# A change to a kernel

A Trainium2 kernel in raw Bass. Each change is traced through the code before it is run; then its result is given, and at the end why.

## The inputs

From the reference program:

~~~python
kernel_name = 'mk_seq_postln_d1_jaxref_r8_ce12b5'
_drawn_inputs = setup_inputs
def setup_inputs(seed: int=0):
    np.random.seed(seed)
    _w = jnp.asarray
    def _L0_attn_setup():
        import jax, jax.numpy as jnp
        import numpy as np
        LN_EPS = 1e-05
        DENOM_EPS = 1e-06
        NUM_HEADS = 16
        def _layer_norm(x, gamma, beta):
            mu = jnp.mean(x, axis=-1, keepdims=True)
            var = jnp.mean(jnp.square(x - mu), axis=-1, keepdims=True)
            return (x - mu) * jax.lax.rsqrt(var + LN_EPS) * gamma + beta
        key = jax.random.key(seed)
        k1, k2, k3 = jax.random.split(key, 3)
        B, L, D = (4, 512, 128)
        x = jax.random.normal(k1, (B, L, D), dtype=jnp.float32)
        gamma = jnp.ones((D,), dtype=jnp.float32)
        beta = jnp.zeros((D,), dtype=jnp.float32)
        Wqkv = jax.random.normal(k2, (D, 3 * D), dtype=jnp.float32) / np.sqrt(D)
        Wout = jax.random.normal(k3, (D, D), dtype=jnp.float32) / np.sqrt(D)
        return {'x': x, 'gamma': gamma, 'beta': beta, 'Wqkv': Wqkv, 'Wout': Wout}
    _L0_attn_in = _L0_attn_setup()
    def _L0_ffn_setup():
        import jax, jax.numpy as jnp
        import numpy as np
        B, S, D, E, F = (2, 256, 128, 14, 256)
        key = jax.random.key(seed)
        k = jax.random.split(key, 4)
        h = jax.random.normal(k[0], (B, S, D), dtype=jnp.float32)
        router_w = jax.random.normal(k[1], (D, E), dtype=jnp.float32) * 0.02
        w1 = jax.random.uniform(k[2], (E, D, F), dtype=jnp.float32, minval=-1.0, maxval=1.0) * float(np.sqrt(6.0 / D))
        w2 = jax.random.uniform(k[3], (E, F, D), dtype=jnp.float32, minval=-1.0, maxval=1.0) * float(np.sqrt(6.0 / F))
        b1 = jnp.zeros((E, F), dtype=jnp.float32)
        b2 = jnp.zeros((E, D), dtype=jnp.float32)
        return {'h': h, 'router_w': router_w, 'w1': w1, 'b1': b1, 'w2': w2, 'b2': b2}
    _L0_ffn_in = _L0_ffn_setup()
    _d = {'L0_attn_x': _L0_attn_in['x'], 'L0_attn_gamma': _L0_attn_in['gamma'], 'L0_attn_beta': _L0_attn_in['beta'], 'L0_attn_Wqkv': _L0_attn_in['Wqkv'], 'L0_attn_Wout': _L0_attn_in['Wout'], 'L0_ffn_router_w': _L0_ffn_in['router_w'], 'L0_ffn_w1': _L0_ffn_in['w1'], 'L0_ffn_b1': _L0_ffn_in['b1'], 'L0_ffn_w2': _L0_ffn_in['w2'], 'L0_ffn_b2': _L0_ffn_in['b2']}
    _x0 = _d['L0_attn_x']
    _d['L0_attn_x'] = jax.random.normal(jax.random.fold_in(jax.random.key(seed), 1), (2, 1024, 128), dtype=_x0.dtype)
    del _x0
    return _d
def setup_inputs(seed=0):
    import zlib
    import numpy as np
    out = dict(_drawn_inputs(seed))
    spreads = {'L0_attn_gamma': (1.0, 0.6),
     'L0_attn_beta': (0.0, 0.1),
     'L0_ffn_b1': (0.0, 0.784),
     'L0_ffn_b2': (0.0, 0.769)}
    factors = {}
    for name, (base, spread) in spreads.items():
        noise = np.random.default_rng([zlib.crc32(name.encode()), seed]).standard_normal(out[name].shape)
        drawn = base * np.exp(spread * noise) if base else spread * noise
        out[name] = jnp.asarray(drawn.astype(out[name].dtype))
    for name, factor in factors.items():
        out[name] = (out[name] * factor).astype(out[name].dtype)
    return out
~~~

## The kernel

This version passes the check below. Parts that the changes do not touch are left out, as marked.

~~~python
from contextlib import ExitStack
import concourse.bass as bass
from concourse import mybir
F32 = mybir.dt.float32
BF16 = mybir.dt.bfloat16
F16 = mybir.dt.float16
I32 = mybir.dt.int32
ALU = mybir.AluOpType
ACT = mybir.ActivationFunctionType
AX = mybir.AxisListType.X
P = 128
D = 128
H, HD = 16, 8
E, F = 14, 256
B, S = 2, 1024
NT = B * S // P
C = 4
NC = NT // C
CB = NC // B
JB = S // P
FC = F // P
# ... lines 22 to 25 left out
U = 4
NP = NT + E - 1
TE = NT + 1
DL = D + E
# ... lines 30 to 43 left out
def build(nc, x, gamma, beta, wqkv, wout, router_w, w1, b1, w2, b2, out):
    with ExitStack() as ctx:
        def sb(name, shape, dt=F32):
            return ctx.enter_context(nc.sbuf_tensor(name, shape, dt))
        def ps(name, shape):
            return ctx.enter_context(nc.psum_tensor(name, shape, F32))
        def sem(name):
            return ctx.enter_context(nc.semaphore(name))
        x1_rows = nc.dram_tensor("x1_rows", [B * S, ROW], F32, kind="Internal").ap()
        out_rows = out.rearrange("b s d -> (b s) d")
        ident = sb("ident", [P, P])
        before = sb("before", [P, P], BF16)
        ones = sb("ones", [P, P], BF16)
        head_mask = sb("head_mask", [P, H])
# ... lines 58 to 64 left out
        col_i = sb("col_i", [P, P], I32)
        col_no = sb("col_no", [P, P], BF16)
        token_i = sb("token_i", [P, NT], I32)
# ... lines 68 to 79 stand in the diff
        vec_cols = sb("vec_cols", [P, E * FC + 2])
        w1_sb = sb("w1_sb", [P, E, WB])
        w2_sb = sb("w2_sb", [P, E, FC, D])
# ... lines 83 to 86 left out
        x_sb = sb("x_sb", [P, NT, D])
        stats = sb("stats", [P, NT, 6])
        mv = sb("mv", [P, NT, 2])
        var2 = sb("var2", [P, NT])
# ... lines 91 to 104 stand in the diff
        q_t = sb("q_t", [P, NT, P])
# ... lines 106 to 113 stand in the diff
        qs_t = sb("qs_t", [P, NT, P])
        from_x = sb("from_x", [P, NT, E])
        lg = sb("lg", [P, NT, E])
# ... lines 117 to 154 left out
        ps_t = ps("ps_t", [P, C, P])
        ps_r = ps("ps_r", [P, C * P])
        ps_q = ps("ps_q", [P, C * P])
        ps_k = ps("ps_k", [P, C, 2 * P])
        ps_a = ps("ps_a", [P, 512])
        ps_o = ps("ps_o", [P, C, 2 * P])
        ps_vec = ps_a[:, 0:E * FC + 2]
# ... lines 162 to 177 stand in the diff
        ps_xt = [ps_t[:, 0, :], ps_r[:, 0:P]]
        ps_h = [ps_q[:, 0:FC * P].rearrange("p (c n) -> p c n", c=FC),
                ps_k[:, 2, 0:FC * P].rearrange("p (c n) -> p c n", c=FC)]
        ps_y = [ps_o[:, 0, 0:D], ps_o[:, 2, 0:D]]
        x_in = [sem(f"x_in{c}") for c in range(NC)]
        vec_in, wqkv_in, wout_in, rw_in = sem("vec_in"), sem("wqkv_in"), sem("wout_in"), sem("rw_in")
        w1_in, w2_in, b2_in, b2k_in = sem("w1_in"), sem("w2_in"), sem("b2_in"), sem("b2k_in")
        pool_c = sem("pool_c")
        filler_ok = sem("filler_ok")
        rc_ps, rc_ok = sem("rc_ps"), sem("rc_ok")
        wot_ps, wot_ok, wor_ps, wor_ok = sem("wot_ps"), sem("wot_ok"), sem("wor_ps"), sem("wor_ok")
        vec_ps, vec_ok, b1_ok = sem("vec_ps"), sem("vec_ok"), sem("b1_ok")
        consts_ok = sem("consts_ok")
        b2_s, b2_split, b2k_zero = sem("b2_s"), sem("b2_split"), sem("b2k_zero")
        eps_zero, eps_ok = sem("eps_zero"), sem("eps_ok")
        dve_s = sem("dve_s")
# ... lines 194 to 206 stand in the diff
        x1_ok = sem("x1_ok")
        chosen_ok, lower_ok = sem("chosen_ok"), sem("lower_ok")
        below_ok, eexp_ok = sem("below_ok"), sem("eexp_ok")
# ... lines 210 to 217 left out
        h_ps, hid_ok, y_ps, y_free = sem("h_ps"), sem("hid_ok"), sem("y_ps"), sem("y_free")
        y_ok, st3_ok, mv3_ok = sem("y_ok"), sem("st3_ok"), sem("mv3_ok")
        w1_cur_in = [sem(f"w1_cur_in{k}") for k in range(U)]
# ... lines 221 to 228 stand in the diff
                                                            skip_runtime_bounds_check_because=KNOWN)[1]
        def tile_of(j, e):
            return nc.s_assert_within(j - e[j], max(0, j - (E - 1)), min(j, NT - 1),
                                      skip_runtime_bounds_check_because=KNOWN)
        @block.sync
        def _(sp):
            def load_x(c):
                b, h = c // CB, c % CB
                src = x[b].rearrange("(p j) d -> p j d", j=JB)[:, C * h:C * h + C, :]
                sp.dma_start(x_sb[:, C * c:C * c + C, :], src).then_inc(x_in[c], 16)
            load_x(0)
            load_x(1)
# ... lines 241 to 246 stand in the diff
            sp.wait_ge(b2k_zero, 1)
            for i in range(3):
                sp.dma_start(b2_k[i:i + 1, :], b2_part[:, i, :]).then_inc(b2k_in, 16)
            def store_x1(c):
                b, h = c // CB, c % CB
                sp.wait_ge(x1_ok, C * c + C)
                sp.wait_ge(weight_ok, c // CB + 1)
                dst = x1_rows.rearrange("(b p j) d -> b p j d", b=B, j=JB)[b][:, C * h:C * h + C, :]
                sp.dma_start(dst, rows[:, C * c:C * c + C, :]).then_inc(x1_out, 16)
            def load_w1(j):
                if j >= U:
                    sp.wait_ge(hid_ok, 2 * (j - U) + 2)
# ... lines 259 to 262 left out
            sp.wait_ge(w1_in, 16)
            sp.wait_ge(b1_ok, 1)
            sp.wait_ge(steps_ok, 1)
# ... lines 266 to 270 left out
        def _(pool):
# ... lines 272 to 274 left out
            pool.wait_ge(pool_c, P_IDENT0)
            pool.affine_select(out=ident[:], in_=ident[:], compare_op=ALU.not_equal, fill=1.0, base=0,
                               pattern=[[-1, P]], channel_multiplier=1).then_inc(pool_c, 1)
            pool.wait_ge(pool_c, P_IDENT)
            pool.tensor_scalar(cen_r[:, 0:D], ident[:], -1.0 / D, None, ALU.add).then_inc(pool_c, 1)
            pool.memset(exponent[:], -0.5).then_inc(pool_c, 1)
            pool.memset(head_mask[:], 1.0).then_inc(pool_c, 1)
            pool.wait_ge(pool_c, P_HM0)
            pool.affine_select(out=head_mask[:], in_=head_mask[:], compare_op=ALU.is_ge, fill=0.0, base=0,
                               pattern=[[-HD, H]], channel_multiplier=1).then_inc(pool_c, 1)
            pool.wait_ge(pool_c, P_HM1)
            pool.affine_select(out=head_mask[:], in_=head_mask[:], compare_op=ALU.is_ge, fill=0.0, base=HD - 1,
                               pattern=[[HD, H]], channel_multiplier=-1).then_inc(pool_c, 1)
            pool.wait_ge(pool_c, P_HEAD)
            pool.tensor_copy(blocks[:], head_mask[:].unsqueeze(2).to_broadcast([P, H, HD])).then_inc(pool_c, 1)
            def power(out_, in_, done):
                pool.tensor_tensor(out_, in_, exponent[:, 0:in_.shape[1]], ALU.pow).then_inc(done, 1)
            def rstd_1(c):
                pool.wait_ge(ve_ok, c + 1)
# ... lines 294 to 304 stand in the diff
                pool.tensor_scalar(neg2m[:], mv[:, :, 0], -2.0, None, ALU.mult).then_inc(neg2m_ok, 1)
                pool.tensor_scalar(neg2m_s[:], mv[:, :, 0], -2.0 * ROOT_D, None, ALU.mult).then_inc(neg2m_ok, 1)
            def split_b2():
# ... lines 308 to 310 left out
                pool.tensor_tensor(b2_rest[:, 0, :], b2_rows[:], b2_part[:, 0, :], ALU.subtract).then_inc(b2_s, 1)
# ... lines 312 to 314 left out
                pool.tensor_tensor(b2_rest[:, 1, :], b2_rest[:, 0, :], b2_part[:, 1, :], ALU.subtract).then_inc(b2_s, 1)
# ... lines 316 to 318 left out
            def first_biases():
                pool.wait_ge(w1_in, 16)
                pool.wait_ge(vec_ok, 1)
                pool.tensor_copy(w1_sb[:, :, F:WB],
                                 vec_cols[:, 0:E * FC].rearrange("p (e c) -> p e c", c=FC)).then_inc(b1_ok, 1)
            def rstd_2(c):
                o = slice(C * c, C * c + C)
                pool.wait_ge(var2_ok, C * c + C)
                pool.tensor_scalar(ve2[:, o], var2[:, o], LN_EPS, None, ALU.add).then_inc(ve2_ok, 1)
                pool.wait_ge(ve2_ok, c + 1)
# ... lines 329 to 344 stand in the diff
                               pattern=[[1, P]], channel_multiplier=-1).then_inc(pool_c, 1)
            pool.iota(prio_i[:], pattern=[[-1, E]], base=E, channel_multiplier=0).then_inc(pool_c, 1)
            pool.iota(step_i[:], pattern=[[-1, E]], base=0, channel_multiplier=1).then_inc(pool_c, 1)
            pool.iota(slot_i[:], pattern=[[P, NT]], base=0, channel_multiplier=1).then_inc(pool_c, 1)
            pool.iota(col_i[:], pattern=[[1, P]], base=0, channel_multiplier=0).then_inc(pool_c, 1)
            for b in range(B):
                t = pool.iota(token_i[:, b * JB:(b + 1) * JB], pattern=[[1, JB]], base=b * S, channel_multiplier=JB)
            t.then_inc(pool_c, 1)
            split_b2()
            first_biases()
            for c in range(NC):
                rstd_2(c)
            last_token = pool.to_reg(B * S - 1)
            pool.wait_ge(x1_out, 16 * NC)
# ... lines 359 to 366 left out
            for j in range(NP + BEHIND):
# ... lines 368 to 371 left out
                for t in applied_at(j):
                    stored += 1
                    pool.wait_ge(y_ok, stored)
                    pool.indirect_dma_start(out_rows, bass.IndirectOffsetOnAxis(ap=source[:, t:t + 1], axis=0),
                                            res[:, t, :], None, bounds_check=last_token,
# ... lines 377 to 387 stand in the diff
                act.copy(vec_cols[:], ps_vec).then_inc(vec_ok, 1)
                act.wait_ge(vec_ok, 1)
# ... lines 390 to 414 stand in the diff
            def widen(c):
                o = slice(c * C * P, (c + 1) * C * P)
                act.wait_ge(rden_ok, c + 1)
                act.copy(q_exp[:, o].rearrange("p (a e) -> p a e", e=HD),
                         rden[:, C * c:C * c + C, :].rearrange("p i h -> p (i h)").unsqueeze(2)
                         .to_broadcast([P, C * H, HD])).then_inc(wide_ok, 1)
            def squares(c):
                act.wait_ge(pre_ok, c + 1)
                act.wait_ge(neg2m_ok, 2)
                for t in range(C * c, C * c + C):
                    act.activation(rows[:, t, 0:D], pre[:, t, :], ACT.Square, bias=neg2m_s[:, t:t + 1], scale=ROOT_D,
                                   accum_out=var2[:, t:t + 1]).then_inc(var2_ok, 1)
            def eexp(p):
                o = slice(PT * p, PT * p + PT)
                act.wait_ge(below_ok, p + 1)
                act.activation(e_exp[:, o, :], scaled[:, o, :], ACT.Exp).then_inc(eexp_ok, 1)
            def x1(c):
                act.wait_ge(shift2_ok, c + 1)
                for t in range(C * c, C * c + C):
                    act.activation(rows[:, t, 0:D], pre[:, t, :], ACT.Identity, bias=shift2[:, t:t + 1],
# ... lines 435 to 473 stand in the diff
            x1(3)
            def tile_t(t):
                act.wait_ge(px_ps, t + 1)
                act.copy(xs_t[:, t, :], ps_xt[t % 2]).then_inc(px_ok, 1)
            def gelu(j, k):
                act.wait_ge(h_ps, j + 1)
                for c in range(FC):
                    act.activation(hid[:, k, c, :], ps_h[j % 2][:, c, :], ACT.Gelu,
                                   bias=w1_cur[:, k, F + c:F + c + 1]).then_inc(hid_ok, 1)
            def apply(t):
                act.wait_ge(shift3_ok, group_of(t) + 1)
                act.activation(res[:, t, :], acc[:, t, 0:D], ACT.Identity, bias=shift3[:, t:t + 1],
                               scale=rstd3[:, t:t + 1]).then_inc(y_ok, 1)
# ... lines 487 to 498 left out
        def _(dve):
            links = [0]
            def link(ins):
                links[0] += 1
                ins.then_inc(dve_s, 1)
                dve.wait_ge(dve_s, links[0])
# ... lines 505 to 510 left out
            def constants():
                dve.wait_ge(pool_c, P_TOKENS)
                dve.tensor_copy(prio[:], prio_i[:]).then_inc(consts_ok, 1)
                dve.tensor_copy(slot_no[:], slot_i[:]).then_inc(consts_ok, 1)
                dve.tensor_copy(col_no[:], col_i[:]).then_inc(consts_ok, 1)
                dve.tensor_copy(token_no[:], token_i[:]).then_inc(consts_ok, 1)
                dve.tensor_scalar(far[:], step_i[:], float(NT - 1), float(4 * NT), ALU.is_ge,
                                  ALU.mult).then_inc(consts_ok, 1)
                dve.memset(after_b[:, :, E:E + 1], 0.0).then_inc(consts_ok, 1)
# ... lines 520 to 525 stand in the diff
                for row, part in EPS_PARTS:
                    dve.memset(eps_k[row:row + 1, :], part).then_inc(eps_ok, 1)
            def stats1(c):
                dve.wait_ge(x_in[c], 16)
                ts = range(C * c, C * c + C)
                for t in ts:
                    last = dve.bn_stats(stats[:, t, :], x_sb[:, t, :])
                link(last)
                for t in ts:
                    last = dve.bn_aggr(mv[:, t, :], stats[:, t, :])
                last.then_inc(mv_ok, 1)
                dve.wait_ge(mv_ok, c + 1)
                dve.tensor_scalar(ve[:, C * c:C * c + C], mv[:, C * c:C * c + C, 1], LN_EPS, None,
                                  ALU.add).then_inc(ve_ok, 1)
# ... lines 540 to 545 stand in the diff
            def elu_q(c):
                o = slice(c * C * P, (c + 1) * C * P)
                dve.wait_ge(q_act, 2 * c + 2)
                dve.scalar_tensor_tensor(out=q_t[:, C * c:C * c + C, :].rearrange("p i n -> p (i n)"), in0=q_exp[:, o],
                                         scalar=1.0, in1=q_pos[:, o], op0=ALU.min, op1=ALU.add).then_inc(q_ok, 1)
            def elu_k(c):
                o = slice(C * c, C * c + C)
                dve.wait_ge(k_act, 2 * c + 2)
                dve.scalar_tensor_tensor(out=k_sb[:, o, :], in0=k_exp[:, o, :], scalar=1.0, in1=k_pos[:, o, :],
# ... lines 555 to 575 stand in the diff
                dve.tensor_tensor(qs_t[:, o, :].rearrange("p i n -> p (i n)"), q_t[:, o, :].rearrange("p i n -> p (i n)"),
                                  r_of(c), ALU.mult).then_inc(qs_ok, 1)
            def attended(c):
                o = slice(C * c, C * c + C)
                dve.wait_ge(wo_ps, c + 1)
                dve.tensor_tensor(lg[:, o, :], ps_o[:, :, D:DL], from_x[:, o, :], ALU.add).then_inc(lg_ok, 1)
                dve.scalar_tensor_tensor(out=pre[:, o, :], in0=x_sb[:, o, :], scalar=2.0, in1=ps_o[:, :, 0:D],
                                         op0=ALU.mult, op1=ALU.add).then_inc(pre_ok, 1)
            def route(p):
                o = slice(PT * p, PT * p + PT)
                prio_b = prio[:].unsqueeze(1).to_broadcast([P, PT, E])
                top_b = top[:, o].unsqueeze(2).to_broadcast([P, PT, E])
                dve.wait_ge(lg_ok, CB * p + CB)
# ... lines 589 to 606 left out
            def place():
# ... lines 608 to 616 left out
                dve.tensor_tensor(ids[:], in_tile[:], token_no[:].unsqueeze(2).to_broadcast([P, NT, NT]),
                                  ALU.mult).then_inc(ids_ok, 1)
# ... lines 619 to 621 left out
            def steps():
                link(dve.tensor_copy(begin_i[:], ps_rank[:, NT, :]))
                link(dve.tensor_scalar(btile_i[:], begin_i[:], 7, None, ALU.logical_shift_right))
                link(dve.tensor_tensor(begun[:, 1:E], btile_i[:, 1:E], step_e[:, 1:E], ALU.is_le))
                dve.tensor_reduce(count[:], begun[:, 1:E], AX, ALU.add).then_inc(count_ok, 1)
# ... lines 627 to 629 left out
            def owned():
                link(dve.tensor_tensor(after_b[:, :, 0:E], begin_i[:].unsqueeze(1).to_broadcast([P, NT, E]),
                                       slot_no[:].unsqueeze(2).to_broadcast([P, NT, E]), ALU.is_le))
                link(dve.tensor_tensor(owner[:], after_b[:, :, 0:E], after_b[:, :, 1:E + 1], ALU.subtract))
# ... lines 634 to 670 stand in the diff
            attended(2)
            attended(3)
# ... lines 673 to 685 left out
            def weighted(t):
                dve.wait_ge(acc_in[t], 16)
                dve.tensor_scalar(share[:, t, :], owner[:, t, :], acc[:, t, D:D + 1], None,
                                  ALU.mult).then_inc(share_ok, 1)
            def add(j):
# ... lines 691 to 703 left out
            for j in range(NP + BEHIND):
# ... lines 705 to 718 left out
                for start, end in GROUPS:
                    if t == end - 1:
                        dve.wait_ge(mv3_ok, end)
                        dve.tensor_scalar(ve3[:, start:end], mv3[:, start:end, 1], LN_EPS, None,
                                          ALU.add).then_inc(ve3_ok, 1)
        @block.tensor
        def _(pe):
# ... lines 726 to 740 stand in the diff
                pe.wait_ge(rw_in, 16)
                mm(ps_rc, cen_r[:, 0:D], rw_sb[:]).then_inc(rc_ps, 1)
            def weights_turn():
# ... lines 744 to 809 stand in the diff
                for i in range(C):
                    last = pe.transpose(r_of(c)[:, i * P:i * P + P], q_exp[:, (C * c + i) * P:(C * c + i + 1) * P], ident[:])
                last.then_inc(rt_ps, 1)
            def attend(c):
                pe.wait_ge(qs_ok, c + 1)
                pe.wait_ge(m_ok, c // CB + 1)
                if c:
# ... lines 817 to 823 stand in the diff
            def ranks(p):
                pe.wait_ge(lower_ok, p + 1)
                pe.wait_ge(chosen_ok, p + 1)
# ... lines 827 to 833 stand in the diff
                        mm(ps_rank[:, t + 1:NT, :], ones[:], chosen[:, t:t + 1, :].to_broadcast([P, NT - 1 - t, E]),
                           False, False)
                mm(ps_rank[:, PT * p:PT * p + PT, :], before[:], chosen[:, PT * p:PT * p + PT, :],
                   False, p == NPAIR - 1).then_inc(rk_ps, 1)
            def invert():
                pe.wait_ge(ids_ok, 1)
                pe.wait_ge(m_ok, B)
                for t in range(NT):
                    pe.wait_ge(spot_ok, t + 1)
                    last = mm(ps_src, at_spot[:, t, :], ids[:, t, :], t == 0, t == NT - 1)
                last.then_inc(src_ps, 1)
            def keep_busy(bank, n):
                for i in range(n):
                    mm(bank, ones[:], nothing[:])
            idle_k = ps_k[:, 2, 0:240]
            idle_q = ps_q[:, 0:240]
            pe.wait_ge(filler_ok, 2)
            keep_busy(idle_k, 16)
# ... lines 852 to 896 stand in the diff
            keep_busy(idle_q, 10)
            ranks(1)
            keep_busy(idle_q, 14)
            invert()
            keep_busy(idle_q, 4)
            pe.wait_ge(count_ok, 1)
            pe.wait_ge(qs_ok, NC)
            mm(ps_row, count[:], ident[:, 0:32]).then_inc(row_ps, 1)
            def turn(t):
# ... lines 906 to 908 left out
                pe.transpose(ps_xt[t % 2], acc[:, t, 0:D], ident[:]).then_inc(px_ps, 1)
            def hidden(j):
# ... lines 911 to 913 left out
                for c in range(FC):
                    last = mm(ps_h[j % 2][:, c, :], w1_cur[:, j % U, c * P:(c + 1) * P], tile)
# ... lines 916 to 954 left out
~~~

## The check

Each version is built for the chip and then run in the instruction-level simulator with its race detector on. The run must end, and the outputs must be finite and agree with the reference within bounds. A version can fail by a data race, a semaphore race, a deadlock, NaN or inf, wrong values, a read of memory that it has not written, or a refusal by the build. The simulator fills memory that was never written with NaN and refuses most reads of bytes that still belong to an earlier tile. The race detector takes semaphore waits and drains, with what follows from them, as order. Queue order serves between TensorE's matmuls and transposes, except in the row-tile case below; on another engine it does not order a compute instruction's write after an earlier compute instruction's read, whatever the distance. It also counts as data races, when nothing orders them, two engines on one PSUM bank and 32-partition quadrant, reads included; two matmuls from different row tiles of one tiling mode into one bank and quadrant; and two Pool instructions in which different Q7 cores both read or both write the same 16 partitions, the cores being counted from each operand's start partition. A wait on an engine's compute instruction covers its earlier compute instructions. Most reads of SBUF or PSUM bytes last written under another tensor's name are refused, padding included.

## Change 1, to the kernel above

~~~diff
--- before.py
+++ after.py
@@ -68,12 +68,19 @@
         token_no = sb("token_no", [P, NT])
         wqkv_sb = sb("wqkv_sb", [P, 3 * D])
         cen_r = sb("cen_r", [P, DL])
+        wk_r = sb("wk_r", [P, DL])
+        wqv_g = sb("wqv_g", [P, 2, D])
+        bq = sb("bq", [P, 1])
+        bv = sb("bv", [1, D])
+        bk_high = sb("bk_high", [P, D], BF16)
+        bk_mid = sb("bk_mid", [P, D], BF16)
+        bk_rest = sb("bk_rest", [P, 2, D])
+        bk_k = sb("bk_k", [P, 2, DL], BF16)
         wo_r = sb("wo_r", [P, DL])
         wo_sb = sb("wo_sb", [P, D])
         wo_t = sb("wo_t", [P, D])
         rw_sb = sb("rw_sb", [P, E])
-        eps_k = sb("eps_k", [P, C * H], BF16)
-        one_col = sb("one_col", [P, 1])
+        eps_k = sb("eps_k", [P, C * P], BF16)
         blocks = sb("blocks", [P, H, HD])
         nothing = sb("nothing", [P, 240], BF16)
         vec_rows = sb("vec_rows", [E * FC + 2, P])
@@ -91,14 +98,14 @@
         ve2 = sb("ve2", [P, NT])
         ve = sb("ve", [P, NT])
         rstd = sb("rstd", [P, NT])
+        shift = sb("shift", [P, NT])
         neg2m = sb("neg2m", [P, NT])
         neg2m_s = sb("neg2m_s", [P, NT])
         rstd2 = sb("rstd2", [P, NT])
         shift2 = sb("shift2", [P, NT])
         exponent = sb("exponent", [P, C])
         std = sb("std", [P, NT])
-        xn = sb("xn", [P, NT, D])
-        xh_t = sb("xh_t", [P, NT, P])
+        xn = sb("xn", [P, NT, D + 1])
         xn_t = sb("xn_t", [P, NT, P])
         q_exp = sb("q_exp", [P, NT * P])
         q_pos = sb("q_pos", [P, NT * P])
@@ -106,8 +113,10 @@
         k_parts = sb("k_parts", [P, 2 * NT, D])
         k_exp, k_pos = k_parts[:, 0:NT, :], k_parts[:, NT:2 * NT, :]
         k_sb = sb("k_sb", [P, NT, D])
-        v_sb = sb("v_sb", [P, NT, D])
-        ks_h = sb("ks_h", [P, B, H])
+        a_sb = sb("a_sb", [P, B, D + 1])
+        at_sb = sb("at_sb", [P, B, D])
+        ks_row = sb("ks_row", [1, B, D])
+        ks_w = sb("ks_w", [P, B, D])
         kv_t = sb("kv_t", [P, B, D])
         m_sb = sb("m_sb", [P, B, DL])
         rden = sb("rden", [P, NT, H])
@@ -162,16 +171,15 @@
         ps_rc = ps_o[:, 0, 0:E]
         ps_wot = ps_o[:, 2, 0:D]
         ps_wor = ps_o[:, 0, 0:DL]
+        ps_bkv = ps_r[:, 0:2 * D]
+        ps_bq = ps_r[:, 2 * D:2 * D + 1]
+        ps_sum = ps_a[:, 0:D + 1]
+        ps_at = ps_a[:, 132:132 + D]
+        ps_ksr = ps_a[0:1, 260:260 + D]
         ps_kvt = ps_a[:, 0:D]
-        ps_ks = ps_a[:, D:D + 1]
         ps_m = ps_a[:, 132:132 + DL]
-        def t_of(c):
-            return ps_r[:].rearrange("p (i n) -> p i n", n=P) if c % 2 else ps_t[:]
         def r_of(c):
             return ps_t[:].rearrange("p i n -> p (i n)") if c % 2 else ps_r[:]
-        def res_of(c):
-            bank = ps_o[:, 0, :] if c % 2 else ps_o[:, 2, :]
-            return bank[:, 0:C * E].rearrange("p (i e) -> p i e", e=E)
         ps_rank = ps_k[:, 0:2, :].rearrange("p i n -> p (i n)")[:, 0:TE * E].rearrange("p (t e) -> p t e", e=E)
         ps_src = ps_a[:, 0:NT]
         ps_row = ps_t[0:1, 1, 0:32]
@@ -194,13 +202,15 @@
         ve_ok, rstd_ok = sem("ve_ok"), sem("rstd_ok")
         var2_ok, ve2_ok, rstd2_ok, shift2_ok = sem("var2_ok"), sem("ve2_ok"), sem("rstd2_ok"), sem("shift2_ok")
         ve3_ok, rstd3_ok, shift3_ok = sem("ve3_ok"), sem("rstd3_ok"), sem("shift3_ok")
-        mv_ok, std_ok, neg2m_ok = sem("mv_ok"), sem("std_ok"), sem("neg2m_ok")
+        mv_ok, std_ok, neg2m_ok, shift_ok, x_ones = sem("mv_ok"), sem("std_ok"), sem("neg2m_ok"), sem("shift_ok"), sem("x_ones")
         xn0_ok, xn_ok = sem("xn0_ok"), sem("xn_ok")
-        xt_ps, xt_ok, xh_ok = sem("xt_ps"), sem("xt_ok"), sem("xh_ok")
-        q_ps, k_ps, res_ps = sem("q_ps"), sem("k_ps"), sem("res_ps")
-        q_act, k_act, v_ok, from_x_ok = sem("q_act"), sem("k_act"), sem("v_ok"), sem("from_x_ok")
+        xt_ps, xt_ok = sem("xt_ps"), sem("xt_ok")
+        q_ps, k_ps = sem("q_ps"), sem("k_ps")
+        q_act, k_act, from_x_ok = sem("q_act"), sem("k_act"), sem("from_x_ok")
+        wg_ok, bias_ps, bias_ok, bk_zero, bk_ok = sem("wg_ok"), sem("bias_ps"), sem("bias_ok"), sem("bk_zero"), sem("bk_ok")
         q_ok, k_ok = sem("q_ok"), sem("k_ok")
-        sum_ps, ks_ok, kvt_ok = sem("sum_ps"), sem("ks_ok"), sem("kvt_ok")
+        sum_ps, sum_ok, ks_ok = sem("sum_ps"), sem("sum_ok"), sem("ks_ok")
+        at_ps, at_ok, kvt_ps, kvt_ok = sem("at_ps"), sem("at_ok"), sem("kvt_ps"), sem("kvt_ok")
         m_ps, m_ok = sem("m_ps"), sem("m_ok")
         den_ps, rden_ok, wide_ok, rt_ps, qs_ok = sem("den_ps"), sem("rden_ok"), sem("wide_ok"), sem("rt_ps"), sem("qs_ok")
         wo_ps, pre_ok, lg_ok = sem("wo_ps"), sem("pre_ok"), sem("lg_ok")
@@ -221,8 +231,8 @@
         out_in = sem("out_in")
         block = ctx.enter_context(nc.Block())
         N_CONSTS = 7
-        (P_IDENT0, P_IDENT, P_CEN, P_EXPONENT, P_HM0, P_HM1, P_HEAD, P_BLOCKS, P_ONE_COL, P_BEF0, P_BEFORE,
-         P_PRIO, P_STEP, P_SLOT, P_COL, P_TOKENS) = range(1, 17)
+        (P_IDENT0, P_IDENT, P_CEN, P_EXPONENT, P_HM0, P_HM1, P_HEAD, P_BLOCKS, P_BEF0, P_BEFORE,
+         P_PRIO, P_STEP, P_SLOT, P_COL, P_TOKENS) = range(1, 16)
         def experts(engine):
             return nc.values_load_multi_w_load_instructions(step_row[0:1, 0:NP], engines=[engine.engine],
                                                             min_val=0, max_val=E - 1,
@@ -241,6 +251,10 @@
             load_x(2)
             load_x(3)
             sp.dma_start(wo_sb[:], wout).then_inc(wout_in, 16)
+            for c in range(NC):
+                sp.wait_ge(x_in[c], 16)
+            sp.wait_ge(wqkv_in, 16)
+            sp.wait_ge(rw_in, 16)
             sp.dma_start(w1_sb[:, :, 0:F], w1.rearrange("e d f -> d e f")).then_inc(w1_in, 16)
             sp.dma_start(w2_sb[:], w2.rearrange("e (c f) d -> f e c d", f=P)).then_inc(w2_in, 16)
             sp.wait_ge(b2_split, 1)
@@ -294,11 +308,10 @@
                 power(rstd[:, C * c:C * c + C], ve[:, C * c:C * c + C], rstd_ok)
             def norm1(c):
                 pool.wait_ge(x_in[c], 16)
-                pool.wait_ge(mv_ok, c + 1)
-                pool.wait_ge(rstd_ok, c + 1)
+                pool.wait_ge(shift_ok, 1)
                 for t in range(C * c, C * c + C):
-                    pool.tensor_scalar(xn[:, t, :], x_sb[:, t, :], mv[:, t, 0:1], rstd[:, t:t + 1],
-                                       ALU.subtract, ALU.mult).then_inc(xn_ok, 1)
+                    pool.tensor_scalar(xn[:, t, 0:D], x_sb[:, t, :], rstd[:, t:t + 1], shift[:, t:t + 1],
+                                       ALU.mult, ALU.add).then_inc(xn_ok, 1)
             def spreads():
                 pool.wait_ge(rstd_ok, NC)
                 pool.tensor_tensor(std[:], ve[:], rstd[:], ALU.mult).then_inc(std_ok, 1)
@@ -329,16 +342,14 @@
                 power(rstd2[:, o], ve2[:, o], rstd2_ok)
                 pool.wait_ge(rstd2_ok, c + 1)
                 pool.tensor_tensor(shift2[:, o], neg2m[:, o], rstd2[:, o], ALU.mult).then_inc(shift2_ok, 1)
+            pool.memset(xn[:, :, D:D + 1], 1.0).then_inc(x_ones, 1)
             pool.wait_ge(pool_c, P_EXPONENT)
             rstd_1(0)
             rstd_1(1)
-            norm1(1)
             rstd_1(2)
-            norm1(2)
             rstd_1(3)
             norm1(3)
             spreads()
-            pool.memset(one_col[:], 1.0).then_inc(pool_c, 1)
             pool.memset(before[:], 1.0).then_inc(pool_c, 1)
             pool.wait_ge(pool_c, P_BEF0)
             pool.affine_select(out=before[:], in_=before[:], compare_op=ALU.is_gt, fill=0.0, base=0,
@@ -377,11 +388,11 @@
                                             oob_is_err=False).then_inc(out_in, 16)
         @block.scalar
         def _(act):
+            act.dma_start(wqkv_sb[:], wqkv).then_inc(wqkv_in, 16)
+            act.dma_start(rw_sb[:], router_w).then_inc(rw_in, 16)
             act.dma_start(vec_rows[E * FC:E * FC + 1, :], gamma.rearrange("(a d) -> a d", a=1)).then_inc(vec_in, 16)
             act.dma_start(vec_rows[E * FC + 1:E * FC + 2, :], beta.rearrange("(a d) -> a d", a=1)).then_inc(vec_in, 16)
             act.dma_start(vec_rows[0:E * FC, :], b1.rearrange("e (c f) -> (e c) f", c=FC)).then_inc(vec_in, 16)
-            act.dma_start(wqkv_sb[:], wqkv).then_inc(wqkv_in, 16)
-            act.dma_start(rw_sb[:], router_w).then_inc(rw_in, 16)
             act.dma_start(b2_rows[:], b2).then_inc(b2_in, 16)
             def vectors():
                 act.wait_ge(vec_ps, 1)
@@ -390,25 +401,38 @@
             def router_weights():
                 act.wait_ge(wot_ps, 1)
                 act.copy(wo_t[:], ps_wot).then_inc(wot_ok, 1)
+            def scale_weights():
+                act.wait_ge(wqkv_in, 16)
+                gamma_col = vec_cols[:, E * FC:E * FC + 1]
+                act.mul(wk_r[:, 0:D], wqkv_sb[:, D:2 * D], gamma_col).then_inc(wg_ok, 1)
+                act.mul(wqv_g[:, 0, :], wqkv_sb[:, 0:D], gamma_col).then_inc(wg_ok, 1)
+                act.mul(wqv_g[:, 1, :], wqkv_sb[:, 2 * D:3 * D], gamma_col).then_inc(wg_ok, 1)
+            def biases():
+                act.wait_ge(bk_ok, 3)
+                act.copy(bq[:], ps_bq).then_inc(bias_ok, 1)
+                act.copy(bv[:], ps_bkv[0:1, D:2 * D]).then_inc(bias_ok, 1)
             def xt(c):
                 act.wait_ge(xt_ps, c + 1)
-                act.activation(xn_t[:, C * c:C * c + C, :], t_of(c), ACT.Identity,
-                               bias=vec_cols[:, E * FC + 1:E * FC + 2],
-                               scale=vec_cols[:, E * FC:E * FC + 1]).then_inc(xt_ok, 1)
-            def xh(c):
-                act.copy(xh_t[:, C * c:C * c + C, :], t_of(c)).then_inc(xh_ok, 1)
+                act.copy(xn_t[:, C * c:C * c + C, :], ps_t[:]).then_inc(xt_ok, 1)
             def q(c):
                 o = slice(c * C * P, (c + 1) * C * P)
                 act.wait_ge(q_ps, c + 1)
-                act.activation(q_exp[:, o], ps_q[:], ACT.Exp).then_inc(q_act, 1)
-                act.activation(q_pos[:, o], ps_q[:], ACT.Relu).then_inc(q_act, 1)
+                if c == 0:
+                    act.wait_ge(bias_ok, 2)
+                act.activation(q_exp[:, o], ps_q[:], ACT.Exp, bias=bq[:]).then_inc(q_act, 1)
+                act.activation(q_pos[:, o], ps_q[:], ACT.Relu, bias=bq[:]).then_inc(q_act, 1)
             def k(c):
                 o = slice(C * c, C * c + C)
                 act.wait_ge(k_ps, c + 1)
                 act.activation(k_exp[:, o, :], ps_k[:, :, 0:D], ACT.Exp).then_inc(k_act, 1)
                 act.activation(k_pos[:, o, :], ps_k[:, :, 0:D], ACT.Relu).then_inc(k_act, 1)
-            def v(c):
-                act.copy(v_sb[:, C * c:C * c + C, :], ps_k[:, :, D:2 * D]).then_inc(v_ok, 1)
+            def sums(b):
+                act.wait_ge(sum_ps, b + 1)
+                act.copy(a_sb[:, b, :], ps_sum).then_inc(sum_ok, 1)
+            def sums_t(b):
+                act.wait_ge(at_ps, b + 1)
+                act.copy(at_sb[:, b, :], ps_at).then_inc(at_ok, 1)
+                act.copy(ks_row[:, b, :], ps_ksr).then_inc(at_ok, 1)
             def heads_out(b):
                 act.wait_ge(m_ps, b + 1)
                 act.copy(m_sb[:, b, :], ps_m).then_inc(m_ok, 1)
@@ -435,39 +459,37 @@
                                    scale=rstd2[:, t:t + 1]).then_inc(x1_ok, 1)
             act.preload_act_table(ACT.Exp)
             vectors()
+            scale_weights()
+            biases()
             xt(0)
             router_weights()
             xt(1)
             k(0)
-            v(0)
-            xh(0)
-            k(1)
-            v(1)
-            xh(1)
             q(0)
             xt(2)
-            xh(2)
+            k(1)
             q(1)
             xt(3)
-            xh(3)
+            k(2)
+            sums(0)
+            sums_t(0)
             heads_out(0)
+            k(3)
             widen(0)
+            q(2)
             widen(1)
-            k(2)
-            v(2)
-            q(2)
-            k(3)
-            v(3)
+            sums(1)
+            sums_t(1)
             q(3)
             heads_out(1)
             widen(2)
             widen(3)
             squares(0)
             squares(1)
-            x1(0)
             squares(2)
             squares(3)
             eexp(0)
+            x1(0)
             x1(1)
             eexp(1)
             x1(2)
@@ -520,6 +542,28 @@
                 dve.wait_ge(consts_ok, N_CONSTS - 1)
                 dve.tensor_tensor(step_e[:], far[:], step_i[:], ALU.add).then_inc(consts_ok, 1)
                 dve.wait_ge(consts_ok, N_CONSTS)
+            def apply1(c):
+                dve.wait_ge(rstd_ok, c + 1)
+                for t in range(C * c, C * c + C):
+                    dve.tensor_scalar(xn[:, t, 0:D], x_sb[:, t, :], mv[:, t, 0:1], rstd[:, t:t + 1],
+                                      ALU.subtract, ALU.mult).then_inc(xn0_ok, 1)
+            def shift1(c):
+                o = slice(C * c, C * c + C)
+                dve.wait_ge(rstd_ok, c + 1)
+                dve.scalar_tensor_tensor(out=shift[:, o], in0=mv[:, o, 0], scalar=-1.0, in1=rstd[:, o],
+                                         op0=ALU.mult, op1=ALU.mult).then_inc(shift_ok, 1)
+            def key_bias():
+                dve.memset(bk_k[:], 0.0).then_inc(bk_zero, 1)
+                dve.wait_ge(bias_ps, 2)
+                bk = ps_bkv[:, 0:D]
+                link(dve.tensor_copy(bk_high[:], bk))
+                link(dve.tensor_tensor(bk_rest[:, 0, :], bk, bk_high[:], ALU.subtract))
+                link(dve.tensor_copy(bk_mid[:], bk_rest[:, 0, :]))
+                dve.tensor_tensor(bk_rest[:, 1, :], bk_rest[:, 0, :], bk_mid[:], ALU.subtract).then_inc(bk_zero, 1)
+                dve.wait_ge(bk_zero, 2)
+                for row, part in ((0, bk_high[0:1, :]), (32, bk_mid[32:33, :]), (64, bk_rest[64:65, 1, :])):
+                    dve.tensor_copy(bk_k[row:row + 1, :, 0:D],
+                                    part.unsqueeze(1).to_broadcast([1, 2, D])).then_inc(bk_ok, 1)
             def eps_parts():
                 dve.memset(eps_k[:], 0.0).then_inc(eps_zero, 1)
                 dve.wait_ge(eps_zero, 1)
@@ -540,6 +584,7 @@
             def router_centred():
                 dve.wait_ge(rc_ps, 1)
                 dve.tensor_copy(cen_r[:, D:DL], ps_rc).then_inc(rc_ok, 1)
+                dve.tensor_copy(wk_r[:, D:DL], ps_rc).then_inc(rc_ok, 1)
             def router_out():
                 dve.wait_ge(wor_ps, 1)
                 dve.tensor_copy(wo_r[:], ps_wor).then_inc(wor_ok, 1)
@@ -555,21 +600,24 @@
                                          op0=ALU.min, op1=ALU.add).then_inc(k_ok, 1)
             def logits_x(c):
                 o = slice(C * c, C * c + C)
-                dve.wait_ge(res_ps, c + 1)
-                dve.wait_ge(std_ok, 1)
-                dve.scalar_tensor_tensor(out=from_x[:, o, :], in0=res_of(c), scalar=2.0,
+                if c == 0:
+                    dve.wait_ge(std_ok, 1)
+                dve.scalar_tensor_tensor(out=from_x[:, o, :], in0=ps_k[:, :, D:DL], scalar=2.0,
                                          in1=std[:, o].unsqueeze(2).to_broadcast([P, C, E]),
                                          op0=ALU.mult, op1=ALU.mult).then_inc(from_x_ok, 1)
+            def key_sums(b):
+                dve.wait_ge(sum_ok, b + 1)
+                dve.wait_ge(pool_c, P_BLOCKS)
+                dve.tensor_scalar(ks_w[:, b, :], blocks[:].rearrange("p h e -> p (h e)"), a_sb[:, b, D:D + 1], None,
+                                  ALU.mult).then_inc(ks_ok, 1)
             def own_heads(b):
-                dve.wait_ge(sum_ps, b + 1)
-                dve.wait_ge(pool_c, P_BLOCKS)
-                dve.tensor_scalar(ks_h[:, b, :], head_mask[:], ps_ks, None, ALU.mult).then_inc(ks_ok, 1)
+                dve.wait_ge(kvt_ps, b + 1)
                 dve.tensor_tensor(kv_t[:, b, :], ps_kvt, blocks[:].rearrange("p h e -> p (h e)"),
                                   ALU.mult).then_inc(kvt_ok, 1)
             def denominators(c):
                 dve.wait_ge(den_ps, c + 1)
                 dve.reciprocal(rden[:, C * c:C * c + C, :].rearrange("p i h -> p (i h)"),
-                               r_of(c)[:, 0:C * H]).then_inc(rden_ok, 1)
+                               r_of(c).rearrange("p (a e) -> p a e", e=HD)[:, :, 0]).then_inc(rden_ok, 1)
             def divide(c):
                 o = slice(C * c, C * c + C)
                 dve.wait_ge(rt_ps, c + 1)
@@ -634,37 +682,40 @@
             eps_parts()
             stats1(0)
             stats1(1)
-            dve.wait_ge(rstd_ok, 1)
-            for t in range(C):
-                dve.tensor_scalar(xn[:, t, :], x_sb[:, t, :], mv[:, t, 0:1], rstd[:, t:t + 1],
-                                  ALU.subtract, ALU.mult).then_inc(xn0_ok, 1)
+            apply1(0)
+            key_bias()
+            apply1(1)
             router_centred()
             stats1(2)
             stats1(3)
+            apply1(2)
+            shift1(3)
             router_out()
             elu_k(0)
             elu_k(1)
             elu_q(0)
+            key_sums(0)
+            logits_x(0)
+            logits_x(1)
+            elu_k(2)
             own_heads(0)
             elu_q(1)
+            logits_x(2)
             denominators(0)
-            logits_x(0)
-            logits_x(1)
             denominators(1)
+            elu_k(3)
             divide(0)
-            logits_x(2)
             logits_x(3)
             divide(1)
-            elu_k(2)
-            constants()
+            elu_q(2)
+            key_sums(1)
             attended(0)
-            elu_q(2)
-            elu_k(3)
-            attended(1)
             own_heads(1)
             elu_q(3)
+            attended(1)
             denominators(2)
             denominators(3)
+            constants()
             route(0)
             divide(2)
             divide(3)
@@ -726,15 +777,14 @@
             def mm(o, l, r, start=True, stop=True):
                 return pe.matmul(o, l, r, start=start, stop=stop)
             def tr_x(c):
+                if c < NC - 1:
+                    pe.wait_ge(xn0_ok, C * c + C)
+                else:
+                    pe.wait_ge(xn_ok, C)
                 if c:
-                    pe.wait_ge(xn_ok, C * c)
-                else:
-                    pe.wait_ge(xn0_ok, C)
-                if c >= 2:
-                    pe.wait_ge(xt_ok, c - 1)
-                    pe.wait_ge(xh_ok, c - 1)
+                    pe.wait_ge(xt_ok, c)
                 for i in range(C):
-                    last = pe.transpose(t_of(c)[:, i, :], xn[:, C * c + i, :], ident[:])
+                    last = pe.transpose(ps_t[:, i, :], xn[:, C * c + i, 0:D], ident[:])
                 last.then_inc(xt_ps, 1)
             def router_centre():
                 pe.wait_ge(pool_c, P_CEN)
@@ -744,66 +794,75 @@
                 pe.wait_ge(wout_in, 16)
                 pe.transpose(ps_wot, wo_sb[:], ident[:]).then_inc(wot_ps, 1)
             def weights_router():
-                pe.wait_ge(rc_ok, 1)
+                pe.wait_ge(rc_ok, 2)
                 pe.wait_ge(wot_ok, 1)
                 mm(ps_wor, wo_t[:], cen_r[:]).then_inc(wor_ps, 1)
+            def biases():
+                beta_col = vec_cols[:, E * FC + 1:E * FC + 2]
+                pe.wait_ge(vec_ok, 1)
+                pe.wait_ge(wqkv_in, 16)
+                mm(ps_bkv, beta_col.to_broadcast([P, P]), wqkv_sb[:, D:3 * D]).then_inc(bias_ps, 1)
+                mm(ps_bq, wqkv_sb[:, 0:D], beta_col).then_inc(bias_ps, 1)
             def proj_q(c):
                 pe.wait_ge(xt_ok, c + 1)
+                pe.wait_ge(wg_ok, 2)
                 if c:
                     pe.wait_ge(q_act, 2 * c)
-                mm(ps_q[:], wqkv_sb[:, 0:D], xn_t[:, C * c:C * c + C, :].rearrange("p i n -> p (i n)")).then_inc(q_ps, 1)
-            def proj_kv(c):
+                mm(ps_q[:], wqv_g[:, 0, :], xn_t[:, C * c:C * c + C, :].rearrange("p i n -> p (i n)")).then_inc(q_ps, 1)
+            def proj_k(c):
                 pe.wait_ge(xt_ok, c + 1)
                 if c:
-                    pe.wait_ge(v_ok, c)
+                    pe.wait_ge(from_x_ok, c)
                     pe.wait_ge(k_act, 2 * c)
-                for i in range(C):
-                    last = mm(ps_k[:, i, :], xn_t[:, C * c + i, :], wqkv_sb[:, D:3 * D])
+                else:
+                    pe.wait_ge(wg_ok, 1)
+                    pe.wait_ge(rc_ok, 2)
+                    pe.wait_ge(bk_ok, 3)
+                    pe.wait_ge(bk_zero, 2)
+                for b in range(2):
+                    mm(ps_k[:, 2 * b:2 * b + 2, 0:DL], ones[:], bk_k[:], True, False)
+                    for i in range(2):
+                        last = mm(ps_k[:, 2 * b + i, 0:DL], xn_t[:, C * c + 2 * b + i, :], wk_r[:], False, i == 1)
                 last.then_inc(k_ps, 1)
-            def residual(c):
-                pe.wait_ge(xh_ok, c + 1)
-                pe.wait_ge(wor_ok, 1)
-                if c >= 2:
-                    pe.wait_ge(from_x_ok, c - 1)
-                for i in range(C):
-                    last = mm(res_of(c)[:, i, :], xh_t[:, C * c + i, :], cen_r[:, D:DL])
-                last.then_inc(res_ps, 1)
-            def sum_kv(c):
+            def sum_k(c):
                 if c == 0:
+                    pe.wait_ge(x_ones, 1)
                     pe.wait_ge(vec_ok, 1)
-                    pe.wait_ge(pool_c, P_ONE_COL)
                 elif c == CB:
                     pe.wait_ge(m_ok, 1)
-                if c % CB == 0:
-                    mm(ps_a[:, 0:D + 1], ones[:], nothing[:, 0:D + 1], True, False)
                 pe.wait_ge(k_ok, c + 1)
-                pe.wait_ge(v_ok, c + 1)
                 for t in range(C * c, C * c + C):
-                    mm(ps_kvt, v_sb[:, t, :], k_sb[:, t, :], False, False)
-                    last = mm(ps_ks, k_sb[:, t, :], one_col[:], False, t % JB == JB - 1)
+                    last = mm(ps_sum, k_sb[:, t, :], xn[:, t, :], t % JB == 0, t % JB == JB - 1)
                 if c % CB == CB - 1:
                     last.then_inc(sum_ps, 1)
+            def turn_sums(b):
+                pe.wait_ge(sum_ok, b + 1)
+                pe.transpose(ps_at, a_sb[:, b, 0:D], ident[:])
+                pe.transpose(ps_ksr, a_sb[:, b, D:D + 1], ident[:]).then_inc(at_ps, 1)
+            def keys_values(b):
+                pe.wait_ge(at_ok, 2 * b + 2)
+                pe.wait_ge(wg_ok, 3)
+                pe.wait_ge(bias_ok, 2)
+                mm(ps_kvt, wqv_g[:, 1, :], at_sb[:, b, :], True, False)
+                mm(ps_kvt, bv[:], ks_row[:, b, :], False, True).then_inc(kvt_ps, 1)
             def values_out(b):
                 pe.wait_ge(kvt_ok, b + 1)
-                pe.wait_ge(ks_ok, b + 1)
                 pe.wait_ge(wor_ok, 1)
                 mm(ps_m, kv_t[:, b, :], wo_r[:]).then_inc(m_ps, 1)
             def den_eps(c):
                 if c == 0:
                     pe.wait_ge(eps_ok, len(EPS_PARTS))
-                if c < 2:
+                    pe.wait_ge(bias_ok, 2)
+                elif c == 1:
                     pe.wait_ge(xt_ok, NC)
-                    pe.wait_ge(xh_ok, NC)
                 else:
                     pe.wait_ge(qs_ok, c - 1)
-                mm(r_of(c)[:, 0:C * H], ones[:], eps_k[:], True, False)
+                mm(r_of(c), ones[:], eps_k[:], True, False)
             def den(c):
-                den_eps(c)
                 pe.wait_ge(ks_ok, c // CB + 1)
                 pe.wait_ge(q_ok, c + 1)
-                den_c = r_of(c)[:, 0:C * H]
                 for i in range(C):
-                    last = mm(den_c[:, H * i:H * i + H], q_t[:, C * c + i, :], ks_h[:, c // CB, :], False, i == C - 1)
+                    last = mm(r_of(c)[:, P * i:P * i + P], q_t[:, C * c + i, :], ks_w[:, c // CB, :], False, i == C - 1)
                 last.then_inc(den_ps, 1)
             def turn_den(c):
                 pe.wait_ge(wide_ok, c + 1)
@@ -817,7 +876,7 @@
                     pe.wait_ge(pre_ok, c)
                     pe.wait_ge(lg_ok, c)
                 else:
-                    pe.wait_ge(from_x_ok, NC)
+                    pe.wait_ge(wor_ok, 1)
                 for i in range(C):
                     last = mm(ps_o[:, i, 0:DL], qs_t[:, C * c + i, :], m_sb[:, c // CB, :])
                 last.then_inc(wo_ps, 1)
@@ -827,7 +886,7 @@
                 if p == 0:
                     pe.wait_ge(pool_c, P_BEFORE)
                     pe.wait_ge(k_act, 2 * NC)
-                    pe.wait_ge(v_ok, NC)
+                    pe.wait_ge(from_x_ok, NC)
                 for t in range(PT * p, PT * p + PT):
                     mm(ps_rank, ones[:], lower[:, t:t + 1, :].to_broadcast([P, TE, E]), t == 0, False)
                     if t + 1 < NT:
@@ -852,45 +911,50 @@
             pe.wait_ge(pool_c, P_IDENT)
             pe.wait_ge(vec_in, 48)
             pe.transpose(ps_vec, vec_rows[:], ident[0:E * FC + 2, 0:E * FC + 2]).then_inc(vec_ps, 1)
-            keep_busy(idle_k, 6)
             router_centre()
-            keep_busy(idle_k, 6)
-            tr_x(0)
+            keep_busy(idle_k, 4)
+            biases()
             weights_turn()
             keep_busy(idle_k, 4)
+            tr_x(0)
+            weights_router()
+            keep_busy(idle_k, 2)
             tr_x(1)
-            pe.wait_ge(wqkv_in, 16)
-            proj_kv(0)
-            weights_router()
+            proj_k(0)
             proj_q(0)
             tr_x(2)
-            proj_kv(1)
-            sum_kv(0)
+            proj_k(1)
+            sum_k(0)
             proj_q(1)
             tr_x(3)
-            sum_kv(1)
-            residual(0)
-            residual(1)
+            proj_k(2)
+            sum_k(1)
+            den_eps(0)
+            den_eps(1)
+            proj_q(2)
+            turn_sums(0)
+            den(0)
+            keys_values(0)
+            den(1)
             values_out(0)
-            den(0)
-            den(1)
-            proj_kv(2)
-            residual(2)
+            proj_k(3)
             turn_den(0)
-            residual(3)
+            sum_k(2)
             turn_den(1)
-            proj_q(2)
-            sum_kv(2)
+            proj_q(3)
             attend(0)
-            proj_kv(3)
+            sum_k(3)
             attend(1)
-            proj_q(3)
-            sum_kv(3)
+            turn_sums(1)
+            den_eps(2)
+            den(2)
+            keys_values(1)
+            den_eps(3)
+            den(3)
             values_out(1)
-            den(2)
-            den(3)
+            keep_busy(idle_q, 4)
+            turn_den(2)
             ranks(0)
-            turn_den(2)
             turn_den(3)
             attend(2)
             attend(3)
~~~

### Trace

1. The hunks, in order.
   - SBUF: adds `wk_r`, `wqv_g`, `bq`, `bv`, `bk_*`, `a_sb`, `at_sb`, `ks_row`, `ks_w` and `shift`; widens `eps_k` and `xn` (a column D); drops `one_col`, `xh_t`, `v_sb`, `ks_h`.
   - PSUM names: `ps_bkv` and `ps_bq` in `ps_r`; `ps_sum`, `ps_at`, `ps_ksr` and `ps_kvt` in `ps_a`; `t_of` and `res_of` are gone.
   - Semaphores: `shift_ok`, `x_ones`, `wg_ok`, `bias_*`, `bk_*`, `sum_ok`, `at_*`, `kvt_ps` are new; `xh_ok`, `v_ok`, `res_ps` are removed; the Pool constants are renumbered to 1..15.
   - Sync: four waits on inputs are put before the w1 load.
   - Pool: memset of `xn` column D, `norm1(3)` only, from `shift`; `one_col` removed.
   - ACT: weight DMAs first; `scale_weights`, `biases`, `sums`, `sums_t`; new call order.
   - DVE: `apply1`, `shift1`, `key_bias`, `key_sums`; `logits_x` reads `ps_k[:, :, D:DL]`; new call order.
   - PE: `biases`, `proj_k`, `sum_k`, `turn_sums`, `keys_values`, `den` with 128 columns; new call order.

2. Space. Two 8 KiB per-partition buffers go (`xh_t`, `v_sb`: 16·128·4 bytes each). The new ones are `wk_r` 568, `wqv_g` 1024, `bk_rest` 1024, `bk_k` 568, `a_sb` 1032, and `at_sb`, `ks_row`, `ks_w` 1024 each, plus small ones. The total shrinks.

3. Pool constants. With `one_col` removed, the increments lose one and `range(1, 16)` gives 15 names with P_BEF0 = 9. The count agrees.

4. Is the bias block ordered? PE `biases` waits `vec_ok` 1 and `wqkv_in` 16, then writes `ps_bkv` (columns 0..255) and `ps_bq` (column 256) in one bank. Both use start, and neither is accumulated on later, so the cleared bits cost nothing. DVE `key_bias` waits `bias_ps` 2, reads the bank, links each step, and posts `bk_ok` 3. ACT `biases` waits `bk_ok` 3 before touching the bank, so ACT and DVE never share it. `den_eps(0)` waits `bias_ok` 2 before PE writes `ps_r` again. The copies start at partitions 0, 32 and 64 after `bk_zero` 2. Ordered.

5. Does `norm1(3)` read bytes that are ready? `shift1(3)` waits `rstd_ok` 4, after `stats1(3)` waited `mv_ok` 4; Pool then waits `shift_ok` 1, which follows its own four power operations. `x*rstd - mean*rstd` is the same value as before. Column D of `xn` is disjoint from columns 0:D, and PE waits `x_ones` 1. It closes.

6. Algebra of the new key path. The bf16 matmul of `ones` and `bk_k` adds the three parts of the bias to columns 0:D and zero to D:DL. It starts the bank (2·142 = 284 columns), and the two fp32 matmuls per bank then accumulate. For i = 0 and 1 in bank b the slices are 0:DL and 256:256+DL, with bits set by the first matmul. The Trainium skill's PSUM page says a matmul without first_mm adds where the bit is set, which is what this needs.

7. Who frees `ps_k` for `proj_k(1)`? The lines are `if c: pe.wait_ge(from_x_ok, c)` and `pe.wait_ge(k_act, 2 * c)`. For c = 1, PE needs `from_x_ok` ≥ 1 and `k_act` ≥ 2. `k(0)` on ACT gives `k_act` 2. `from_x_ok` is incremented by `logits_x` alone, so `logits_x(0)` must run first.

8. Where does `logits_x(0)` stand on DVE? The printed call list after the change is `router_out()`, `elu_k(0)`, `elu_k(1)`, `elu_q(0)`, `key_sums(0)`, `logits_x(0)`, `logits_x(1)`. So `elu_k(1)` comes before it. Its wait is `dve.wait_ge(k_act, 2 * c + 2)`, that is `k_act` ≥ 4. `k_act` 3 and 4 come from ACT `k(1)`, whose first line is `act.wait_ge(k_ps, c + 1)`, that is `k_ps` ≥ 2. `k_ps` 2 is the increment at the end of `proj_k(1)`.

9. The circle by hand. PE finishes `proj_k(0)` (`k_ps` = 1), `proj_q(0)` and `tr_x(2)`, then stops at `from_x_ok` ≥ 1 with the value 0. ACT runs `k(0)` (`k_act` = 2), `q(0)` and `xt(2)`, then stops in `k(1)` with `k_ps` = 1. DVE runs `elu_k(0)` and stops in `elu_k(1)` with `k_act` = 2. Could another increment release one of the three? `logits_x(0)` lies behind `elu_k(1)` on the same DVE stream, which cannot pass a blocked wait; no other printed line increments `from_x_ok`. The main lists of all three engines are printed in full around this point.

10. Is PE certain to reach that place? `weights_router` needs `rc_ok` 2 (DVE `router_centred`, after `apply1(1)`) and `wot_ok` (ACT after `xt(0)`, whose tiles come from `apply1(0)`). `tr_x(2)` needs `xn0_ok` 12 and `xt_ok` 2; `apply1(2)` waits `rstd_ok` 3 and precedes the blocked call. Both are satisfied.

11. The next round has the same shape. `key_sums(0)` waits `sum_ok` 1, from `sum_k(1)`, which PE issues after `proj_k(2)`; that waits `from_x_ok` 2 from `logits_x(1)`, which stands after `key_sums(0)`. A second cycle lies behind the first.

12. Does anything fail earlier? Before the stop, the bank users are separated: `ps_o` bank 0 is rewritten after `rc_ok` 2, and `ps_t` after `xt_ok`. The new DVE operations take at most one PSUM tensor. No build refusal shows in the printed operands. The forecast is a circular wait of PE, ACT and DVE at the second key projection, on every schedule.

Verdict before the run: it deadlocks (chance of passing: 2 in 100).

### Result

The version deadlocked.

~~~text
DeadlockException: Deadlock detected!
simulate(): machine quiescent with 31 timeline(s) still parked — deadlock:
  core 0 I-1918: parked on SemWait { wait: SyncWait { sync_type: semaphore, id: 152, ant_name: Some("from_x_ok"), wait_mode: sem_ge_imm, wait_value: Some(1), wait_reg: None }, receive_overhead_ns: 12 }
  core 0 I-436: parked on SemWait { wait: SyncWait { sync_type: semaphore, id: 132, ant_name: Some("var2_ok"), wait_mode: sem_ge_imm, wait_value: Some(4), wait_reg: None }, receive_overhead_ns: 35 }
  core 0 I-570: parked on SemWait { wait: SyncWait { sync_type: semaphore, id: 149, ant_name: Some("k_ps"), wait_mode: sem_ge_imm, wait_value: Some(2), wait_reg: None }, receive_overhead_ns: 8 }
[cut]
~~~

## Trying a fix

Steps 7 to 9 found it: `from_x_ok` ≥ 1 is PE in `proj_k(1)`, `k_ps` ≥ 2 is ACT in `k(1)`; DVE's line is cut. `var2_ok` ≥ 4 is Pool downstream in `rstd_2(0)`. Step 11's second circle needs `logits_x(1)` moved too.

~~~diff
--- before.py
+++ after.py
@@ -693,9 +693,9 @@
             router_out()
             elu_k(0)
+            logits_x(0)
             elu_k(1)
+            logits_x(1)
             elu_q(0)
             key_sums(0)
-            logits_x(0)
-            logits_x(1)
             elu_k(2)
             own_heads(0)
~~~

Each `logits_x(c)` now follows `elu_k(c)`, whose `k_act` wait also keeps ACT off `ps_k`, and precedes the DVE calls that need the next projection. `std_ok` needs only `shift1(3)`, issued earlier. Counts and space stay unchanged. Walking the later `sum_ok`, `den_ps`, `rt_ps` and `wo_ps` waits finds no further circle. The remaining risk is a race or wrong value in the new bias or one-row matmul path that the deadlock hid. Chance of passing: 82 in 100.

The patched version passed the check.

The pass confirms that the new DVE order breaks both circles; it was not run on a chip. It cures the fault and adds no wait. It gives up the place of `elu_k(1)` ahead of `logits_x(0)`, and that of `elu_q(0)` and `key_sums(0)` ahead of both `logits_x` calls. The moves of `logits_x(0)` and `logits_x(1)` were not tested apart.

## Why change 1 failed

The deciding rule is that an engine's stream cannot pass its own unmet wait, so an increment written behind that wait cannot help to meet it. It shows in the code and the message. Before the change `proj_kv(1)` waited on `xt_ok`, `v_ok` and `k_act`, all given by ACT. The Trainium skill's page on debugging hangs lists unsatisfiable semaphore waits as a cause, so a chip would hang too (not run).

The trace in hindsight. Steps 7 to 9 decided it, and the message confirms the PE and ACT stops that step 9 gave. The DVE stop rests on the printed code.

Step 1 miscounts the waits added on Sync before the w1 load: there are six (four on `x_in`, one on `wqkv_in`, one on `rw_in`), not four. This does not touch the forecast.

The second cycle of step 11 stands in the code, but no run reached it. The patched version lacks it, because `logits_x(1)` now precedes `key_sums(0)`.

Steps 4 to 6 gain support from the patched version, which keeps those lines and passes.

To carry over. When a change makes the refill of a reused buffer wait for another engine, follow the release semaphore to its increment and check that no earlier call on that engine's stream waits, directly or through other engines, for that refill.
